# A change to a kernel

A Trainium2 kernel in Tile. Each change is traced through the code before it is run; then its result is given, and at the end why.

## The inputs

From the reference program:

~~~python
kernel_name = 'mk_adaln_attn_ffn_d2_seqx_r4_903e4a'
~~~

The reference program's inputs, by name, type and shape:

~~~text
x: float32 [8, 512, 256]
cond_1024: float32 [8, 256]
L0_cond_weight: float32 [1, 256, 256, 1]
L0_attn_adj_rows: int32 [32768]
L0_attn_adj_cols: int32 [32768]
L0_attn_adj_vals: float32 [32768]
L0_attn_wq: float32 [256, 64]
L0_attn_wk: float32 [256, 64]
L0_attn_wv_w: float32 [256, 256]
L0_attn_wv_b: float32 [256]
L0_attn_qkv_w: float32 [256, 1536]
L0_attn_out_w: float32 [512, 256]
L0_attn_out_b: float32 [256]
L0_attn_conv_w: float32 [8, 1, 33, 1]
L0_cond2_Wx: float32 [256, 1024]
L0_cond2_Wh: float32 [256, 1024]
L0_cond2_b: float32 [1024]
L0_ffn_Wq: float32 [256, 1024]
L0_ffn_bq: float32 [1024]
L0_ffn_Wk: float32 [256, 1024]
L0_ffn_bk: float32 [1024]
L0_ffn_Wv: float32 [256, 1024]
L0_ffn_bv: float32 [1024]
L0_ffn_Wr: float32 [256, 16]
L0_ffn_br: float32 [16]
L0_ffn_Wo: float32 [256, 256]
L0_ffn_bo: float32 [256]
L1_cond_base_up: float32 [256, 256]
L1_cond_base_down: float32 [256, 256]
L1_cond_ln_gamma: float32 [256]
L1_cond_ln_beta: float32 [256]
L1_cond_W1: float32 [256, 256]
L1_cond_bias1: float32 [256]
L1_cond_W2: float32 [256, 8192]
L1_cond_bias2: float32 [8192]
L1_attn_norm_weight: float32 [256]
L1_attn_w_qkv: float32 [3072, 256]
L1_attn_w_out: float32 [256, 1024]
L1_attn_persist_mem: float32 [16, 4, 64]
L1_cond2_Wx: float32 [256, 256]
L1_cond2_Wh: float32 [256, 256]
L1_cond2_b: float32 [256]
L1_ffn_gate_w: float32 [256, 16]
L1_ffn_gate_b: float32 [16]
L1_ffn_shared_wg: float32 [256, 128]
L1_ffn_shared_wu: float32 [256, 128]
L1_ffn_shared_wd: float32 [128, 256]
L1_ffn_experts_wg: float32 [16, 256, 128]
L1_ffn_experts_wu: float32 [16, 256, 128]
L1_ffn_experts_wd: float32 [16, 128, 256]
~~~

## The kernel

This version passes the check below. Parts that the changes do not touch are left out, as marked.

~~~python
from contextlib import ExitStack
import numpy as np
import concourse.bass as bass
import concourse.tile as tile
from concourse import mybir
from concourse.masks import make_causal_mask, make_identity
F32 = mybir.dt.float32
I32 = mybir.dt.int32
U32 = mybir.dt.uint32
AF = mybir.ActivationFunctionType
ALU = mybir.AluOpType
AX = mybir.AxisListType
PSUM = bass.MemoryType.PSUM
DRAM = bass.MemoryType.DRAM
P = 128
B = 8
S = 512
D = 256
E = 32768
NEG = -1.0e30
GT = 16
TB = 128
class State:
    def __init__(self, tc, inp, es):
        self.tc, self.nc, self.inp = tc, tc.nc, inp
        nc = self.nc
        c = es.enter_context(tc.tile_pool(name="const", bufs=1))
        self.ident = c.tile([P, P], F32, name="ident")
        make_identity(nc, self.ident)
        self.ones = c.tile([P, P], F32, name="ones")
        nc.vector.memset(self.ones, 1.0)
        self.cols = c.tile([P, 10], F32, name="cols")
        nc.sync.dma_start(out=self.cols, in_=inp["cols"])
        self.cond = c.tile([B, D], F32, name="cond")
        nc.sync.dma_start(out=self.cond, in_=inp["cond"])
        self.condT = c.tile([P, 2, B], F32, name="condT")
        condp = c.tile([B, D], F32, name="condp")
        nc.sync.dma_start(out=condp, in_=inp["cond_p"])
        self.h0T = c.tile([P, 2, B], F32, name="h0T")
        self.xT = c.tile([P, 2, B, S], F32, name="xT")
        with tc.tile_pool(name="c_ps", bufs=1, space=PSUM) as ps:
            pt = ps.tile([P, 2, B], F32, name="pt")
            for k in range(2):
                nc.tensor.transpose(pt[:, k, :], self.cond[:, k * P : (k + 1) * P], self.ident[:B, :B])
            nc.vector.tensor_copy(self.condT, pt)
            ph = ps.tile([P, 2, B], F32, name="ph")
            for k in range(2):
                nc.tensor.transpose(ph[:, k, :], condp[:, k * P : (k + 1) * P], self.ident[:B, :B])
            nc.vector.tensor_copy(self.h0T, ph)
    def pool(self, es, name, bufs=1, space=None):
        if space is None:
            return es.enter_context(self.tc.tile_pool(name=name, bufs=bufs))
        return es.enter_context(self.tc.tile_pool(name=name, bufs=bufs, space=space))
def bcast_rows(ap, parts, dims, offset=0):
    return bass.AP(ap.tensor, ap.offset + offset, [[0, parts]] + [list(d) for d in dims])
def load_kp(nc, pool, src, name, n, k=2, eng=None):
# ... lines 57 to 59 left out
def nystrom(K, dr, denseT, xgT):
    nc, inp = K.nc, K.inp
    ident, ones = K.ident, K.ones
    mm = nc.tensor.matmul
    H, PR, M = 8, 4, 64
    with ExitStack() as es:
        npool = K.pool(es, "n")
        big = K.pool(es, "n_big", 7)
        sp = K.pool(es, "n_s", 2)
# ... lines 69 to 106 left out
        for pr in range(PR):
# ... lines 108 to 116 left out
        for pr in range(PR):
# ... lines 118 to 144 left out
        rs = npool.tile([P, 1], F32, name="rs")
# ... lines 146 to 153 left out
        X = npool.tile([P, PR, M], F32, name="X")
        nc.vector.tensor_copy(X, a2[:, :, 0, :])
        pX = pairs(X, eyes, "pX")
        XT = npool.tile([P, PR, M], F32, name="XT")
        nc.scalar.copy(XT, pX)
        Z = zp.tile([P, PR, M], F32, name="Z", tag="Z")
        ZT = zp.tile([P, PR, M], F32, name="ZT", tag="ZT")
        nc.vector.tensor_scalar(Z, XT, rs, None, ALU.mult)
        nc.vector.tensor_scalar(ZT, X, rs, None, ALU.mult)
        for it in range(6):
            py = pairs(XT, Z, "py")
            pyt = pairs(Z, XT, "pyt")
            T = zp.tile([P, PR, M], F32, name="T", tag="T")
            YT = zp.tile([P, PR, M], F32, name="YT", tag="YT")
# ... lines 168 to 171 left out
                T = zp.tile([P, PR, M], F32, name="T", tag="T")
# ... lines 173 to 175 left out
            Z = zp.tile([P, PR, M], F32, name="Z", tag="Z")
            ZT = zp.tile([P, PR, M], F32, name="ZT", tag="ZT")
# ... lines 178 to 181 left out
        for pr in range(PR):
# ... lines 183 to 194 left out
        for pr in range(PR):
# ... lines 196 to 237 left out
        pw = pairs(ZT, kv, "pw")
# ... lines 239 to 241 left out
        for pr in range(PR):
            po = pp.tile([P, S], F32, name="po", tag="po")
# ... lines 244 to 253 left out
            pg = ps.tile([P, S], F32, name="pg", tag="mm")
# ... lines 255 to 259 left out
    ident, xT = K.ident, K.xT
    mm = nc.tensor.matmul
    with ExitStack() as es:
        tp = K.pool(es, "a_wt")
        ep = K.pool(es, "a_e", 8)
        sp = K.pool(es, "a_w", 3)
# ... lines 266 to 298 left out
                pd = ps.tile([P, 2, D], F32, name="pd", tag="mm")
# ... lines 300 to 306 left out
                pt = ps.tile([P, 2, 2, P], F32, name="pt", tag="mm")
# ... lines 308 to 312 left out
def edge_sums(K, enc0, ps, pq, dr, alpha):
    nc, inp = K.nc, K.inp
    mm = nc.tensor.matmul
    NE = E // P
    with ExitStack() as es:
        xp = K.pool(es, "x")
        sp = K.pool(es, "x_s", 3)
        rows = xp.tile([P, NE], I32, name="rows")
# ... lines 321 to 326 left out
        half = xp.tile([P, NE], I32, name="half")
# ... lines 328 to 333 left out
        iota = xp.tile([P, 32], F32, name="iota")
        nc.gpsimd.iota(iota, [[1, 32]], base=0, channel_multiplier=0, allow_small_or_imprecise_dtypes=True)
        rf = xp.tile([P, NE], F32, name="rf")
# ... lines 337 to 349 left out
        for dst, w, sc in ((q0, wq, 1.0 / 8.0), (k0, wk, 1.0)):
# ... lines 351 to 372 left out
        GR = 16
# ... lines 374 to 391 left out
        pr = ps.tile([P, S], F32, name="pr", tag="mm")
# ... lines 393 to 395 left out
        nc.vector.tensor_reduce(nmA, pr, AX.X, ALU.max, negate=True)
        nc.scalar.activation(alpha, pr, AF.Exp, bias=nmA, accum_out=smA)
# ... lines 398 to 401 left out
    xT = K.xT
    mm = nc.tensor.matmul
# ... lines 404 to 443 left out
        hT, lw = states()
# ... lines 445 to 460 left out
    for _ in range(5):
# ... lines 462 to 465 left out
    wx = load_kp(nc, wp, inp["lstm_wx"], "wx", 1024)
# ... lines 467 to 479 left out
    ident, xT = K.ident, K.xT
    mm = nc.tensor.matmul
    STT = nc.vector.scalar_tensor_tensor
    XB = GT
    RB = 8
    with ExitStack() as es:
        wp = K.pool(es, "l_w")
        sp = K.pool(es, "l_s", 3)
        rp = K.pool(es, "l_r", 2)
        xp = K.pool(es, "l_xw", 2)
        psx = K.pool(es, "l_px", 1, PSUM)
        psg = K.pool(es, "l_pg", 1, PSUM)
        wx, wh, bias = weights
        h0 = wp.tile([P, 2, B], F32, name="h0")
        nc.vector.tensor_scalar(h0, K.h0T, 2.0, None, ALU.mult)
        pick = ident.rearrange("p (b t) -> p t b", b=B)
# ... lines 496 to 499 left out
        X = sp.tile([P, 4, 2, B], F32, name="X", tag="X")
        nc.vector.memset(X[:, 3], 0.0)
        def project(t0):
            xw = xp.tile([P, 1024], F32, name="xw", tag="xw")
            px = psx.tile([P, 1024], F32, name="px", tag="px")
            xc = xp.tile([P, 2, P], F32, name="xc", tag="xc")
# ... lines 506 to 522 left out
        proj = project(0)
        xw = next(proj)
        for _ in proj:
            pass
        proj = iter(())
        nxt = None
        ring = None
        seed(0, xw)
        E = mybir.EngineType
        es.enter_context(K.tc.manual_schedule(engines={E.PE, E.Activation, E.DVE}))
# ... lines 533 to 535 left out
                ring = rp.tile([P, RB, 2, B], F32, name="ring", tag="ring")
# ... lines 537 to 546 left out
            G = sp.tile([P, 4, 2, 32], F32, name="G", tag="G")
# ... lines 548 to 552 left out
            pr = sp.tile([P, 2, 2, B], F32, name="pr", tag="pr")
            STT(pr, X[:, 0:2], 1.0, X[:, 2:4], ALU.add, ALU.mult)
            X = sp.tile([P, 4, 2, B], F32, name="X", tag="X")
# ... lines 556 to 571 left out
        for _ in extra:
            pass
def routed_heads(K, hT, T):
    nc, inp = K.nc, K.inp
    ident, ones, xT = K.ident, K.ones, K.xT
    mm = nc.tensor.matmul
    NH, NA = 16, 4
    with ExitStack() as es:
        wp = K.pool(es, "f_w")
# ... lines 581 to 584 left out
        sp = K.pool(es, "f_s", 4)
        pj = K.pool(es, "f_pj", 2, PSUM)
# ... lines 587 to 589 left out
        wr = load_kp(nc, wp, inp["moh_wr"], "wr", NH)
# ... lines 591 to 601 left out
        nc.vector.tensor_reduce(nm, lg, AX.X, ALU.max, negate=True)
# ... lines 603 to 605 left out
        top = wp.tile([B, 8], F32, name="top")
        topi = wp.tile([B, 8], U32, name="topi")
        nc.vector.max(out=top, in_=lg)
        nc.vector.max_index(out=topi, in_max=top, in_values=lg)
# ... lines 610 to 634 left out
        pcol = wp.tile([P, 2], F32, name="pcol")
        nc.gpsimd.iota(pcol, [[P, 2]], base=0, channel_multiplier=1, allow_small_or_imprecise_dtypes=True)
# ... lines 637 to 650 left out
        W, Q, V, SM, ET, OT = {}, {}, {}, {}, {}, {}
# ... lines 652 to 726 left out
                pt = ptr.tile([P, 4, P], F32, name="pt", tag="pt")
# ... lines 728 to 736 left out
            po = pj.tile([P, 2, P], F32, name="po", tag="pj")
# ... lines 738 to 744 left out
        def output(b):
            for dc in range(2):
                px = pj.tile([P, S], F32, name="px", tag="pj")
# ... lines 748 to 757 left out
        for n in range(len(units) + 2):
            if n < len(units):
# ... lines 760 to 770 left out
                if n == 9:
                    T.constants(K, wp, pj.tile([64, D], F32, name="ppv", tag="pj"))
# ... lines 773 to 779 left out
class Layer1:
    def __init__(self, K, es, wd):
        nc, inp = K.nc, K.inp
        self.wd = wd
        wp = K.pool(es, "t_w")
        self.down = load_kp(nc, wp, inp["base_down"], "down", D)
        self.up = load_kp(nc, wp, inp["base_upT"], "up", D)
        self.cos = wp.tile([P, S], F32, name="cos")
        self.sin = wp.tile([P, S], F32, name="sin")
        self.pmk = wp.tile([P, 4, 2, 4], F32, name="pmk")
        self.pmkd = wp.tile([P, 4, 2, 16], F32, name="pmkd")
        self.pmo = wp.tile([64, D], F32, name="pmo")
        self.mask = wp.tile([P, 4 + S], F32, name="mask")
        for t, n in ((self.cos, "cos"), (self.sin, "sin"), (self.pmk, "pm_k"), (self.pmkd, "pm_kd")):
            nc.sync.dma_start(out=t, in_=inp[n])
        self.wqkv = load_kp(nc, wp, inp["w_qkvT"], "wqkv", 3072)
        self.wout = load_kp(nc, wp, inp["w_outT"], "wout", D, k=8)
# ... lines 797 to 802 left out
        for pr in range(8):
            nc.tensor.matmul(bank, pmv[:, pr, :], self.wout[:, pr, :], start=(pr == 0), stop=(pr == 7))
        nc.vector.tensor_copy(self.pmo, bank)
def adaptive_hidden(K, hT):
    nc, inp = K.nc, K.inp
    mm = nc.tensor.matmul
    with ExitStack() as es:
        wp = K.pool(es, "d_w")
# ... lines 811 to 831 left out
        pt = ps.tile([P, 2, B], F32, name="pt", tag="ps")
# ... lines 833 to 835 left out
        for m in range(2):
            ph = ps.tile([P, B], F32, name="ph", tag="ps")
# ... lines 838 to 840 left out
def adaptive_weights(K, wd, hT):
    nc, inp = K.nc, K.inp
    mm = nc.tensor.matmul
    with ExitStack() as es:
        sp = K.pool(es, "d_s", 2)
        ps = K.pool(es, "d_ps", 1, PSUM)
        for n in range(16):
# ... lines 848 to 852 left out
            pw = ps.tile([B, S], F32, name="pw", tag="ps")
# ... lines 854 to 860 left out
class Attention:
    def __init__(self, K, T, es):
        self.K, self.T, nc = K, T, K.nc
        yp = self.yp = K.pool(es, "t_y", 1)
        self.eps = yp.tile([P, 1], F32, name="eps")
        nc.vector.memset(self.eps, float(np.finfo(np.float32).eps))
        self.hp = K.pool(es, "t_h", 2)
        self.vp = K.pool(es, "t_v", 3)
        self.qp = K.pool(es, "t_q", 2)
        self.rp = K.pool(es, "t_r", 3)
        self.mp = K.pool(es, "t_m", 9)
        self.ep = K.pool(es, "t_e", 8)
        self.op = K.pool(es, "t_o", 5)
        self.sp = K.pool(es, "t_s", 4)
        self.pmm = K.pool(es, "t_pm", 2, PSUM)
        self.ptr = K.pool(es, "t_pt", 2, PSUM)
        self.psc = K.pool(es, "t_sc", 4, PSUM)
        self.y, self.hn, self.q, self.k, self.v = {}, {}, {}, {}, {}
        self.sm, self.eT, self.oT, self.pme = {}, {}, {}, {}
    def bank(self, shape, name):
        return self.pmm.tile(shape, F32, name=name, tag="mm")
    def adapt(self, b):
        K, T, nc, mm = self.K, self.T, self.K.nc, self.K.nc.tensor.matmul
# ... lines 884 to 887 left out
        for dst, base, lhs, rhs in ((Wd, T.down, 2, 3), (Wu, T.up, 1, 0)):
            pw = self.bank([P, 2, D], "pw")
# ... lines 890 to 899 left out
    def residual(self, b):
        K, nc, mm = self.K, self.K.nc, self.K.nc.tensor.matmul
        y = self.yp.tile([P, 2, S], F32, name="y")
        for m in range(2):
            py = self.bank([P, S], "py")
# ... lines 905 to 909 left out
        K, nc, mm, y = self.K, self.K.nc, self.K.nc.tensor.matmul, self.y
# ... lines 911 to 921 left out
    def rotated(self, b, g, i):
        K, T, nc, mm = self.K, self.T, self.K.nc, self.K.nc.tensor.matmul
# ... lines 924 to 928 left out
        A, R = [], []
# ... lines 930 to 941 left out
    def values(self, b, g):
        T, nc, mm = self.T, self.K.nc, self.K.nc.tensor.matmul
        v = self.v[b, g] = self.vp.tile([P, 4, D], F32, name="v", tag="v")
        for cc in range(2):
            pv = self.bank([P, 2, D], "pv")
            for i in range(2):
                at = (2 * cc + i) * P
# ... lines 949 to 951 left out
    def scores(self, b, g, c):
        T, nc, mm = self.T, self.K.nc, self.K.nc.tensor.matmul
# ... lines 954 to 956 left out
        at = slice(c * P, n)
        lo = 4 if c == 3 else 0
# ... lines 959 to 982 left out
        for a2 in range(2):
            nc.vector.reciprocal(rc[:, 2 * a2 : 2 * a2 + 2], su[:, 2 * a2 : 2 * a2 + 2])
            for a in (2 * a2, 2 * a2 + 1):
                nc.vector.tensor_scalar(sm[a][:, 0:w], sm[a][:, 0:w], rc[:, a : a + 1], None, ALU.mult)
        if g == 0:
            self.pme[b, c] = self.sp.tile([P, 16, 4], F32, name="pme", tag=f"pme{c}", bufs=2)
# ... lines 989 to 991 left out
    def transposes(self, b, g, c):
        K, nc = self.K, self.K.nc
        sm = self.sm.pop((b, g, c))
        eT = self.eT[b, g, c] = []
        for a in range(4):
            pt = self.ptr.tile([P, 4, P], F32, name="pt", tag="pt")
            for j in range(c + 1):
                nc.tensor.transpose(pt[:, j, :], sm[a][:, 4 + j * P : 4 + (j + 1) * P], K.ident)
            t = self.ep.tile([P, 4, P], F32, name="eT", tag="eT")
            (nc.scalar.copy if a == 3 else nc.vector.tensor_copy)(t[:, 0 : c + 1, :], pt[:, 0 : c + 1, :])
            eT.append(t)
    def average(self, b, g, c):
        nc, mm = self.K.nc, self.K.nc.tensor.matmul
        eT, v = self.eT.pop((b, g, c)), self.v[b, g]
        if c == 0:
            self.oT[b, g] = self.op.tile([P, 2, S], F32, name="oT", tag="oT")
        po = self.bank([P, 2, P], "po")
        for pr in range(2):
            for j in range(c + 1):
                for f in range(2):
                    a = 2 * pr + f
                    mm(po[64 * f : 64 * f + 64, pr, :], v[:, j, 64 * a : 64 * a + 64], eT[a][:, j, :], start=(j == 0), stop=(j == c))
        nc.scalar.copy(self.oT[b, g][:, :, c * P : (c + 1) * P], po)
    def output(self, b, dc):
        K, T, nc, mm = self.K, self.T, self.K.nc, self.K.nc.tensor.matmul
        if dc == 0:
            pt = self.bank([64, 4, P], "ptm")
            for c in range(4):
                nc.tensor.transpose(pt[:, c, :], self.pme.pop((b, c)).rearrange("p h m -> p (h m)"), K.ident)
            self.eM = self.yp.tile([64, S], F32, name="eM")
            nc.vector.tensor_copy(self.eM, pt.rearrange("p c q -> p (c q)"))
        o = slice(dc * P, dc * P + P)
        px = self.bank([P, S], "px")
        for g in range(4):
            for pr in range(2):
                mm(px, T.wout[:, 2 * g + pr, o], self.oT[b, g][:, pr, :], start=(g == 0 and pr == 0), stop=False)
        mm(px, T.pmo[:, o], self.eM, start=False, stop=True)
        nc.vector.tensor_tensor(K.xT[:, dc, b, :], px, K.xT[:, dc, b, :], ALU.add)
def l1_attention(K, T):
    with ExitStack() as es:
        A = Attention(K, T, es)
        A.adapt(0)
        A.residual(0)
        A.norm(0)
        for i in (1, 0):
            A.rotated(0, 0, i)
        A.values(0, 0)
        units = [(b, g, c) for b in range(B) for g in range(4) for c in range(4)]
        for n in range(len(units) + 2):
            if n < len(units):
                b, g, c = units[n]
                A.scores(b, g, c)
                nb, ng = (b, g + 1) if g < 3 else (b + 1, 0)
                if nb < B:
                    if c == 0:
                        A.rotated(nb, ng, 1)
                    elif c == 1:
                        A.rotated(nb, ng, 0)
                    elif c == 2:
                        A.values(nb, ng)
                if c == 3 and g < 3 and b + 1 < B:
                    (A.adapt, A.residual, A.norm)[g](b + 1)
            if 0 < n <= len(units):
                A.transposes(*units[n - 1])
            if n > 1:
                A.average(*units[n - 2])
                b, g, c = units[n - 2]
                if b and g == 0 and c < 2:
                    A.output(b - 1, c)
        for dc in range(2):
            A.output(B - 1, dc)
# ... lines 1063 to 1277 stand in the diff
        wp = K.pool(es, "m_w")
        M = Scope()
        M.NT = (2 * B * TB + 16 * (P - 1)) // P
        dr = K.pool(es, "m_dram", 1, DRAM)
        M.xs = [dr.tile([M.NT * P, D], F32, name=f"xs{i}") for i in range(2)]
        M.ys = [dr.tile([M.NT * P, D], F32, name=f"ys{i}") for i in range(2)]
        zero = wp.tile([P, D], F32, name="zero")
        nc.vector.memset(zero, 0.0)
        for i in range(2):
            nc.scalar.dma_start(
                out=M.xs[i].rearrange("(m p) d -> p m d", p=P), in_=zero.unsqueeze(1).to_broadcast([P, M.NT, D])
            )
        M.experts = inp["experts"]
        M.wx = load_kp(nc, wp, inp["rnn_wx"], "wx", 256)
        M.wh = load_kp(nc, wp, inp["rnn_wh"], "wh", 256)
        M.rbias = wp.tile([P, D], F32, name="rbias")
        nc.sync.dma_start(out=M.rbias, in_=inp["rnn_b"].partition_broadcast(P))
        M.wr = load_kp(nc, wp, inp["gate_w"], "wr", 16)
        M.rb = wp.tile([P, 16], F32, name="rb")
        nc.sync.dma_start(out=M.rb, in_=inp["gate_b"].partition_broadcast(P))
        M.wg = load_kp(nc, wp, inp["shared_wg"], "wg", P)
        M.wu = load_kp(nc, wp, inp["shared_wu"], "wu", P)
        M.wd = wp.tile([P, D], F32, name="wd")
        nc.sync.dma_start(out=M.wd, in_=inp["shared_wd"])
        M.iota = wp.tile([P, 16], F32, name="iota")
        M.tile = wp.tile([P, M.NT], F32, name="tile")
        M.pcol = wp.tile([P, 1], F32, name="pcol")
        col = wp.tile([P, P], F32, name="col")
        for t, n, m in ((M.iota, 16, 0), (M.tile, M.NT, 0), (M.pcol, 1, 1), (col, P, 0)):
            nc.gpsimd.iota(t, [[1, n]], base=0, channel_multiplier=m, allow_small_or_imprecise_dtypes=True)
# ... lines 1308 to 1347 stand in the diff
    "ada_w1", "ada_w2", "ada_b2", "ln_gamma", "ln_beta", "base_down", "base_upT",
    "w_qkvT", "w_outT", "cos", "sin", "pm_k", "pm_kd", "pm_v",
    "rnn_wx", "rnn_wh", "rnn_b", "gate_w", "gate_b", "shared_wg", "shared_wu", "shared_wd", "experts",
]
def two_layers_kernel(tc, *args):
    inp, out = dict(zip(NAMES, args)), args[-1]
    with ExitStack() as es:
        K = State(tc, inp, es)
        with tc.tile_pool(name="wd", bufs=1, space=DRAM) as dp, ExitStack() as eh:
            wd = dp.tile([B, 8192], F32, name="wd")
            gT = eh.enter_context(tc.tile_pool(name="gT", bufs=1, side="right")).tile([P, 2, B], F32, name="gT")
            el = eh.enter_context(ExitStack())
            def states():
                hp = eh.enter_context(tc.tile_pool(name="hT", bufs=1, side="right"))
                lw = el.enter_context(tc.tile_pool(name="l_w", bufs=1, side="right"))
                return hp.tile([P, 2, B, S], F32, name="hT"), lw
            with ExitStack() as e0:
                adaptive_hidden(K, gT)
                hT, rest, weights = l0_attention(K, e0, states)
                lstm(K, hT, rest, weights, adaptive_weights(K, wd, gT))
            el.close()
            with ExitStack() as e1:
                T = Layer1(K, e1, wd)
                routed_heads(K, hT, T)
                eh.close()
                l1_attention(K, T)
        rnn_moe(K, out)
def rope_tables():
    d = 64
    inv = np.float32(1.0) / np.power(np.float32(10000.0), np.arange(0, d, 2, dtype=np.float32) / np.float32(d))
    ang = np.tile(np.arange(S, dtype=np.float32)[None, :] * inv.astype(np.float32)[:, None], (4, 1))
    return np.cos(ang), np.sin(ang)
FEATURES = np.arange(D).reshape(4, 2, 32).transpose(1, 0, 2).reshape(D)
def lay_out(i):
    i = {k: np.asarray(v) for k, v in i.items()}
    F = FEATURES
    def two(n):
        v = i[n] if n == "L1_cond_bias1" else i[n][F]
        return v.reshape(2, P).T
    def heads(n):
        return i["L0_ffn_" + n].reshape(D, 16, 64)[F].transpose(1, 0, 2)
    def gates(w):
        w = w.reshape(w.shape[:-1] + (4, 4, 64))
        return w[..., [0, 1, 3, 2], :, :].swapaxes(-2, -3).reshape(w.shape[:-3] + (1024,))
    def rank_major(w):
        w = w.reshape(w.shape[:-1] + (4, D, 8)).swapaxes(-1, -2)
        return np.stack([w[..., n, :, F].transpose(1, 2, 0) if n % 2 == 0 and w.ndim > 3 else w[..., n, :, :][..., F] if n % 2 == 0 else w[..., n, :, :] for n in range(4)], -3).reshape(w.shape[:-3] + (-1,))
# ... lines 1395 to 1403 left out
    for pr in range(8):
        for f in range(2):
            pmvd[f, :, pr, pr, f, :] = pm[2 * pr + f].T
# ... lines 1407 to 1409 left out
    return dict(
# ... lines 1411 to 1422 left out
        weightT=i["L0_cond_weight"][0, :, :, 0].T,
# ... lines 1424 to 1429 left out
        rows=i["L0_attn_adj_rows"],
# ... lines 1431 to 1459 left out
        experts=np.concatenate(
# ... lines 1461 to 1468 left out
def kernel(**inputs):
# ... lines 1470 to 1474 left out
    for name in NAMES:
        a = np.ascontiguousarray(laid[name])
        arrays[f"in_{name}_dram"] = a
        args.append(nc.dram_tensor(f"in_{name}_dram", a.shape, mybir.dt.from_np(a.dtype), kind="ExternalInput").ap())
    args.append(nc.dram_tensor("out_0_dram", (B, S, D), F32, kind="ExternalOutput").ap())
# ... lines 1480 to 1483 left out
~~~

## The check

Each version is built for the chip and then run in the instruction-level simulator with its race detector on. The run must end, and the outputs must be finite and agree with the reference within bounds. A version can fail by a data race, a semaphore race, a deadlock, NaN or inf, wrong values, a read of memory that it has not written, or a refusal by the build. The simulator fills memory that was never written with NaN and refuses most reads of bytes that still belong to an earlier tile. Tile gives a tile its slot at its first write; tiles of one tag take their slots in the order in which the code first writes them, while other ready work may be reordered; a deadlock over slots is found when the kernel is built.

## Change 1, to the kernel above

~~~diff
--- before.py
+++ after.py
@@ -1063,215 +1063,273 @@
 class Scope:
     pass
 XB = 16
-RB = 8
-def rnn_project(K, M, t0):
-    nc, mm = K.nc, K.nc.tensor.matmul
-    xc = M.xp.tile([P, 2, P], F32, name="xc", tag="xc")
+NB = S // TB
+def chunk_x(K, M, n, tag):
+    xc = M.hp.tile([P, 2, P], F32, name=tag, tag=tag)
     for k in range(2):
-        nc.vector.tensor_copy(xc[:, k].rearrange("p (b t) -> p b t", b=B), K.xT[:, k, :, t0 : t0 + XB])
-    yield
-    px = M.psx.tile([P, D], F32, name="px", tag="px")
-    for k in range(2):
-        mm(px, xc[:, k], M.wx[:, k, :], start=(k == 0), stop=(k == 1))
-        yield
-    M.nxt = M.xp.tile([P, D], F32, name="xw", tag="xw")
-    nc.vector.tensor_tensor(M.nxt, px, M.rbias, ALU.add)
-    yield
+        K.nc.gpsimd.tensor_copy(xc[:, k].rearrange("p (b t) -> p b t", b=B), K.xT[:, k, :, n * XB : (n + 1) * XB])
+    return xc
+def rnn_project(K, M):
+    for n in range(1, S // XB):
+        xc = chunk_x(K, M, n, "xp")
+        yield 0
+        px = M.psx.tile([P, D], F32, name="px", tag="px")
+        for k in range(2):
+            K.nc.tensor.matmul(px, xc[:, k], M.wx[:, k, :], start=(k == 0), stop=(k == 1))
+            if k == 1:
+                M.later(lambda n=n, px=px: K.nc.vector.tensor_tensor(M.xw[:, n, :], px, M.rbias, ALU.add))
+            yield 1
 def rnn_seed(K, M, t):
     pick = K.ident.rearrange("p (b t) -> p t b", b=B)
     for j in range(4):
-        K.nc.tensor.matmul(M.pg[t % 2][32 * j : 32 * j + B], pick[:, t % XB, :], M.xw[:, 64 * j : 64 * j + 64], start=True, stop=False)
+        K.nc.tensor.matmul(
+            M.pg[t % 2][32 * j : 32 * j + B], pick[:, t % XB, :], M.xw[:, t // XB, 64 * j : 64 * j + 64], start=True, stop=False
+        )
 def rnn_step(K, M, t):
     nc, mm = K.nc, K.nc.tensor.matmul
-    at = t % RB
+    at = t % XB
     if at == 0:
-        M.last, M.ring = M.ring, M.rg.tile([P, RB, 2, 32], F32, name="ring", tag="ring")
-    if t % TB == 0:
-        M.hc = M.tp.tile([P, 2, B * TB], F32, name="hc", tag="hc")
-        M.hx = M.tp.tile([P, 2, B * TB], F32, name="hx", tag="hx")
+        M.last, M.ring = M.ring, M.rg.tile([P, XB, 2, 32], F32, name="ring", tag="ring")
     pg = M.pg[t % 2]
     for k in range(2):
-        hp = K.h0T[:, k, :] if t == 0 else (M.ring[:, at - 1, k, 0:B] if at else M.last[:, RB - 1, k, 0:B])
+        hp = K.h0T[:, k, :] if t == 0 else (M.ring[:, at - 1, k, 0:B] if at else M.last[:, XB - 1, k, 0:B])
         for j in range(4):
             mm(pg[32 * j : 32 * j + B], hp, M.wh[:, k, 64 * j : 64 * j + 64], start=False, stop=(k == 1))
+    if t + 1 < S:
+        rnn_seed(K, M, t + 1)
     h = M.hp.tile([P, 64], F32, name="h", tag="h")
     nc.scalar.activation(h, pg, AF.Tanh)
     nc.vector.transpose(M.ring[:, at].rearrange("p k b -> p (k b)"), h)
-    if t + 1 < S:
-        if t % XB == 0 and t + XB < S:
-            M.proj = rnn_project(K, M, t + XB)
-        next(M.proj, None)
-        if t % XB == XB - 1:
-            M.xw = M.nxt
-        rnn_seed(K, M, t + 1)
-    if at == RB - 1:
-        lo = (t - at) % TB
+class Experts:
+    NE = 16
+    def __init__(self, K, M, nb):
+        self.K, self.M, self.nb = K, M, nb
+        self.xs, self.ys = M.xs[nb % 2], M.ys[nb % 2]
+        self.hr, self.acc = [], []
+        self.top, self.topi = self.rp("top", [8, 8]), self.rp("topi", [8, 8], U32)
+    def rp(self, name, shape, dt=F32):
+        return self.M.rp.tile([P] + shape, dt, name=name, tag=name)
+    def chunk(self, c, ring):
+        K, M, NE = self.K, self.M, self.NE
+        nc, mm, later = K.nc, K.nc.tensor.matmul, M.later
+        t0 = self.nb * TB + c * XB
+        hT = M.hp.tile([P, 2, B, XB], F32, name="hT", tag="hT")
         for k in range(2):
-            h3 = M.ring[:, :, k, 0:B].rearrange("p t b -> p b t")
-            hc = M.hc[:, k].rearrange("p (b t) -> p b t", b=B)[:, :, lo : lo + RB]
-            hx = M.hx[:, k].rearrange("p (b t) -> p b t", b=B)[:, :, lo : lo + RB]
-            nc.gpsimd.tensor_copy(hc, h3)
-            nc.gpsimd.tensor_tensor(hx, K.xT[:, k, :, t - at : t + 1], h3, ALU.add)
-def moe_block(K, M, t0):
-    nc = K.nc
-    mm = nc.tensor.matmul
-    NE, NT = 16, M.NT
-    nb = (t0 // TB) % 2
-    hc, hx, xs, ys = M.hc, M.hx, M.xs[nb], M.ys[nb]
-    yield
-    pr = M.pgu.tile([P, B, NE], F32, name="pr", tag="gu")
-    for c in range(B):
+            nc.gpsimd.tensor_copy(hT[:, k], ring[:, :, k, 0:B].rearrange("p t b -> p b t"))
+        xc = chunk_x(K, M, t0 // XB, "xc")
+        hk = [hT[:, k].rearrange("p b t -> p (b t)") for k in range(2)]
+        yield 0
+        yield 0
+        pr = M.pd.tile([P, NE], F32, name="pr", tag="pd")
         for k in range(2):
-            mm(pr[:, c, :], hc[:, k, c * P : (c + 1) * P], M.wr[:, k, :], start=(k == 0), stop=(k == 1))
-        yield
-    rl = M.rp.tile([P, B, NE], F32, name="rl", tag="rl")
-    nc.vector.tensor_tensor(rl, pr, M.rb.unsqueeze(1).to_broadcast([P, B, NE]), ALU.add)
-    nc.scalar.activation(rl, rl, AF.Sigmoid)
-    top = M.rp.tile([P, B, 8], F32, name="top", tag="top")
-    topi = M.rp.tile([P, B, 8], U32, name="topi", tag="topi")
-    for c in range(B):
-        nc.vector.max(out=top[:, c, :], in_=rl[:, c, :])
-        nc.vector.max_index(out=topi[:, c, :], in_max=top[:, c, :], in_values=rl[:, c, :])
-        yield
-    ti = M.rp.tile([P, B, 2], F32, name="ti", tag="ti")
-    nc.vector.tensor_copy(ti, topi[:, :, 0:2])
-    rs = M.rp.tile([P, B], F32, name="rs", tag="rs")
-    tw = M.rp.tile([P, B, 2], F32, name="tw", tag="tw")
-    nc.vector.tensor_tensor(rs, top[:, :, 0], top[:, :, 1], ALU.add)
-    nc.vector.reciprocal(rs, rs)
-    nc.vector.tensor_tensor(tw, top[:, :, 0:2], rs.unsqueeze(2).to_broadcast([P, B, 2]), ALU.mult)
-    yield
-    oh = [M.rp.tile([P, B, NE], F32, name=f"oh{i}", tag=f"oh{i}") for i in range(2)]
-    for i in range(2):
-        nc.vector.tensor_tensor(oh[i], M.iota.unsqueeze(1).to_broadcast([P, B, NE]), ti[:, :, i : i + 1].to_broadcast([P, B, NE]), ALU.is_equal)
-    both = M.rp.tile([P, B, NE], F32, name="both", tag="both")
-    nc.vector.tensor_tensor(both, oh[0], oh[1], ALU.add)
-    run = M.rp.tile([P, B + 1, NE], F32, name="run", tag="run")
-    nc.vector.memset(run[:, 0, :], 0.0)
-    for c in range(B):
-        nc.vector.tensor_tensor(run[:, c + 1, :], run[:, c, :], both[:, c, :], ALU.add)
-        yield
-    pk = M.pgu.tile([P, B + 1, NE], F32, name="pk", tag="gu")
-    mm(pk[:, 0:B, :].rearrange("p c e -> p (c e)"), M.before, both.rearrange("p c e -> p (c e)"), start=True, stop=False)
-    mm(pk[:, 0:B, :].rearrange("p c e -> p (c e)"), K.ones, run[:, 0:B, :].rearrange("p c e -> p (c e)"), start=False, stop=True)
-    mm(pk[:, B, :], K.ones, run[:, B, :], start=True, stop=True)
-    yield
-    ni = M.rp.tile([P, NE], I32, name="ni", tag="ni")
-    nt = M.rp.tile([P, NE], F32, name="nt", tag="nt")
-    end = M.rp.tile([P, NE], F32, name="end", tag="end")
-    nc.vector.tensor_scalar(ni, pk[:, B, :], 127.0, None, ALU.add)
-    nc.vector.tensor_scalar(ni, ni, 7, None, ALU.arith_shift_right)
-    nc.vector.tensor_copy(nt, ni)
-    nc.vector.tensor_tensor_scan(end, K.ones[:, 0:NE], nt, 0.0, ALU.mult, ALU.add)
-    base = M.rp.tile([P, NE], F32, name="base", tag="base")
-    nc.vector.tensor_tensor(base, end, nt, ALU.subtract)
-    nc.vector.tensor_scalar(base, base, float(P), None, ALU.mult)
-    rk = M.rp.tile([P, B, NE], F32, name="rk", tag="rk")
-    nc.vector.tensor_tensor(rk, pk[:, 0:B, :], base.unsqueeze(1).to_broadcast([P, B, NE]), ALU.add)
-    yield
-    row = M.rp.tile([P, B, 2], I32, name="row", tag="row")
-    rf = M.rp.tile([P, B, 2], F32, name="rf", tag="rf")
-    for i in range(2):
-        nc.vector.tensor_tensor(oh[i], oh[i], rk, ALU.mult)
-        nc.vector.tensor_reduce(rf[:, :, i], oh[i], AX.X, ALU.add)
-    nc.vector.tensor_copy(row, rf)
-    le = M.rp.tile([P, NT, NE], F32, name="le", tag="le")
-    nc.vector.tensor_tensor(le, end.unsqueeze(1).to_broadcast([P, NT, NE]), M.tile.unsqueeze(2).to_broadcast([P, NT, NE]), ALU.is_le)
-    ex = M.rp.tile([P, NT], F32, name="ex", tag="ex")
-    nc.vector.tensor_reduce(ex, le, AX.X, ALU.add)
-    nc.vector.tensor_scalar(ex, ex, float(NE - 1), float(P), ALU.min, ALU.mult)
-    wrow = M.rp.tile([P, NT], I32, name="wrow", tag="wrow")
-    nc.vector.tensor_scalar(wrow, ex, M.pcol, None, ALU.add)
-    yield
-    for c in range(B):
+            mm(pr, hk[k], M.wr[:, k, :], start=(k == 0), stop=(k == 1))
         pt = M.pxt.tile([P, 2, P], F32, name="pt", tag="xt")
         for k in range(2):
-            nc.tensor.transpose(pt[:, k, :], hc[:, k, c * P : (c + 1) * P], K.ident)
-        hr = M.sp.tile([P, D], F32, name="hr", tag="hr")
-        nc.scalar.copy(hr, pt.rearrange("p k t -> p (k t)"))
+            nc.tensor.transpose(pt[:, k, :], hk[k], K.ident)
+        hr = M.ap.tile([P, D], F32, name="hr", tag="hr", bufs=18)
+        self.hr.append(hr)
+        rl = M.sp.tile([P, NE], F32, name="rl", tag="rl")
+        def logits():
+            nc.vector.tensor_tensor(rl, pr, M.rb, ALU.add)
+            nc.scalar.activation(rl, rl, AF.Sigmoid)
+            nc.scalar.copy(hr, pt.rearrange("p k t -> p (k t)"))
+        later(logits)
+        pw = M.pgu.tile([P, 2, P], F32, name="pw", tag="gu")
+        mm(pw[:, 0], M.wg[:, 0, :], hk[0], start=True, stop=False)
+        yield 1
+        mm(pw[:, 0], M.wg[:, 1, :], hk[1], start=False, stop=True)
+        for k in range(2):
+            mm(pw[:, 1], M.wu[:, k, :], hk[k], start=(k == 0), stop=(k == 1))
+        a = M.sp.tile([P, P], F32, name="a", tag="a")
+        def act():
+            nc.scalar.activation(a, pw[:, 0], AF.Sigmoid)
+            nc.vector.max(out=self.top[:, c, :], in_=rl)
+            nc.vector.max_index(out=self.topi[:, c, :], in_max=self.top[:, c, :], in_values=rl)
+            nc.vector.tensor_tensor(a, pw[:, 0], a, ALU.mult)
+        later(act)
+        yield 1
+        later(lambda: nc.vector.tensor_tensor(a, pw[:, 1], a, ALU.mult))
+        yield 0
+        yield 0
+        pd = M.pd.tile([P, D], F32, name="pd", tag="pd")
+        mm(pd, a, M.wd, start=True, stop=False)
+        yield 1
+        pj = pd.rearrange("p (j k r) -> p k j r", j=4, k=2)
+        for k in range(2):
+            mm(pj[:, k], xc[:, k], K.ident, start=False, stop=(k == 1))
+        acc = M.ap.tile([P, D], F32, name="acc", tag="acc", bufs=22)
+        self.acc.append(acc)
+        later(
+            lambda: nc.vector.tensor_tensor(
+                acc.rearrange("p (j k r) -> p j k r", j=4, k=2),
+                pd.rearrange("p (j k r) -> p j k r", j=4, k=2),
+                hr.rearrange("p (k j r) -> p j k r", j=4, k=2),
+                ALU.add,
+            )
+        )
+        yield 1
+    def rank(self):
+        K, M, NE, NT, rp, top = self.K, self.M, self.NE, self.M.NT, self.rp, self.top
+        nc, mm, C = K.nc, K.nc.tensor.matmul, TB // XB
+        ti = rp("ti", [C, 2])
+        nc.vector.tensor_copy(ti, self.topi[:, :, 0:2])
+        oh = [rp(f"oh{i}", [C, NE]) for i in range(2)]
         for i in range(2):
+            nc.vector.tensor_tensor(
+                oh[i], M.iota.unsqueeze(1).to_broadcast([P, C, NE]), ti[:, :, i : i + 1].to_broadcast([P, C, NE]), ALU.is_equal
+            )
+        yield 0
+        both = rp("both", [C, NE])
+        nc.vector.tensor_tensor(both, oh[0], oh[1], ALU.add)
+        run, half = rp("run", [C + 1, NE]), rp("half", [C + 1, NE])
+        nc.vector.memset(run[:, 0, :], 0.0)
+        nc.vector.tensor_copy(run[:, 1 : C + 1, :], both)
+        yield 0
+        src, dst = run, half
+        for d in (1, 2, 4):
+            nc.vector.tensor_copy(dst[:, 0:d, :], src[:, 0:d, :])
+            nc.vector.tensor_tensor(dst[:, d:, :], src[:, d:, :], src[:, 0 : C + 1 - d, :], ALU.add)
+            src, dst = dst, src
+            if d == 2:
+                yield 0
+        run = src
+        yield 0
+        pk = M.psx.tile([P, C + 1, NE], F32, name="pk", tag="px")
+        mm(pk[:, 0:C, :].rearrange("p c e -> p (c e)"), M.before, both.rearrange("p c e -> p (c e)"), start=True, stop=False)
+        mm(pk[:, 0:C, :].rearrange("p c e -> p (c e)"), K.ones, run[:, 0:C, :].rearrange("p c e -> p (c e)"), start=False, stop=True)
+        mm(pk[:, C, :], K.ones, run[:, C, :], start=True, stop=True)
+        yield 0
+        ni, nt, end, base = rp("ni", [NE], I32), rp("nt", [NE]), rp("end", [NE]), rp("base", [NE])
+        nc.vector.tensor_scalar(ni, pk[:, C, :], 127.0, None, ALU.add)
+        nc.vector.tensor_scalar(ni, ni, 7, None, ALU.arith_shift_right)
+        nc.vector.tensor_copy(nt, ni)
+        yield 0
+        nc.vector.tensor_tensor_scan(end, K.ones[:, 0:NE], nt, 0.0, ALU.mult, ALU.add)
+        nc.vector.tensor_tensor(base, end, nt, ALU.subtract)
+        nc.vector.tensor_scalar(base, base, float(P), None, ALU.mult)
+        yield 0
+        rk = rp("rk", [C, NE])
+        nc.vector.tensor_tensor(rk, pk[:, 0:C, :], base.unsqueeze(1).to_broadcast([P, C, NE]), ALU.add)
+        self.row, rf = rp("row", [C, 2], I32), rp("rf", [C, 2])
+        for i in range(2):
+            nc.vector.tensor_tensor(oh[i], oh[i], rk, ALU.mult)
+            nc.vector.tensor_reduce(rf[:, :, i], oh[i], AX.X, ALU.add)
+            if i == 0:
+                yield 0
+        nc.vector.tensor_copy(self.row, rf)
+        group = f"scatter{self.nb}"
+        for c in range(C):
+            for i in range(2):
+                w = nc.gpsimd.indirect_dma_start(
+                    out=self.xs[:, :],
+                    out_offset=bass.IndirectOffsetOnAxis(ap=self.row[:, c, i : i + 1], axis=0),
+                    in_=self.hr[c],
+                    in_offset=None,
+                )
+                K.tc.declare_no_dep(w.ins, group=group, reason="rows of their own")
+                K.tc.add_to_no_dep_group(group, w.ins)
+        yield 0
+        le = M.rp.tile([P, NT, NE], F32, name="le", tag="le", bufs=1)
+        nc.vector.tensor_tensor(le, end.unsqueeze(1).to_broadcast([P, NT, NE]), M.tile.unsqueeze(2).to_broadcast([P, NT, NE]), ALU.is_le)
+        yield 0
+        ex = rp("ex", [NT])
+        nc.vector.tensor_reduce(ex, le, AX.X, ALU.add)
+        yield 0
+        nc.vector.tensor_scalar(ex, ex, float(NE - 1), float(P), ALU.min, ALU.mult)
+        self.wrow = rp("wrow", [NT], I32)
+        nc.vector.tensor_scalar(self.wrow, ex, M.pcol, None, ALU.add)
+        rs = rp("rs", [C])
+        self.tw = rp("tw", [C, 2])
+        nc.vector.tensor_tensor(rs, top[:, :, 0], top[:, :, 1], ALU.add)
+        yield 0
+        nc.vector.reciprocal(rs, rs)
+        nc.vector.tensor_tensor(self.tw, top[:, :, 0:2], rs.unsqueeze(2).to_broadcast([P, C, 2]), ALU.mult)
+        yield 0
+    def tiles(self):
+        K, M, NT = self.K, self.M, self.M.NT
+        nc, mm, later = K.nc, K.nc.tensor.matmul, M.later
+        W, X, G, A, T = {}, {}, {}, {}, {}
+        def fetch(m):
+            W[m] = M.wp.tile([P, 768], F32, name="w", tag="w")
             nc.gpsimd.indirect_dma_start(
-                out=xs[:, :], out_offset=bass.IndirectOffsetOnAxis(ap=row[:, c, i : i + 1], axis=0), in_=hr, in_offset=None
+                out=W[m], out_offset=None, in_=M.experts, in_offset=bass.IndirectOffsetOnAxis(ap=self.wrow[:, m : m + 1], axis=0)
             )
-        yield
-    acc = M.ap.tile([P, B, D], F32, name="acc", tag="acc")
-    for n in range(2):
-        ph = []
-        for w in (M.wg, M.wu):
-            p_ = M.pgu.tile([P, 512], F32, name="p_", tag="gu")
-            for k in range(2):
-                mm(p_, w[:, k, :], hc[:, k, n * 512 : (n + 1) * 512], start=(k == 0), stop=(k == 1))
-            ph.append(p_)
-            yield
-        a = M.sp.tile([P, 512], F32, name="a", tag="a")
-        nc.scalar.activation(a, ph[0], AF.Sigmoid)
-        nc.vector.tensor_tensor(a, ph[0], a, ALU.mult)
-        nc.vector.tensor_tensor(a, ph[1], a, ALU.mult)
-        for c in range(4):
-            pd = M.pd.tile([P, D], F32, name="pd", tag="pd")
-            at = 4 * n + c
-            mm(pd, a[:, c * P : (c + 1) * P], M.wd, start=True, stop=False)
-            for k in range(2):
-                mm(pd.rearrange("p (j k r) -> p k j r", j=4, k=2)[:, k], hx[:, k, at * P : (at + 1) * P], K.ident, start=False, stop=(k == 1))
-            nc.scalar.copy(acc[:, at, :], pd)
-            yield
-    W, X, A = {}, {}, {}
-    def fetch(m):
-        W[m] = M.wp.tile([P, 768], F32, name="w", tag="w")
-        nc.gpsimd.indirect_dma_start(
-            out=W[m], out_offset=None, in_=M.experts, in_offset=bass.IndirectOffsetOnAxis(ap=wrow[:, m : m + 1], axis=0)
-        )
-        x = M.sp.tile([P, D], F32, name="x", tag="x")
-        nc.sync.dma_start(out=x, in_=xs[m * P : (m + 1) * P, :])
-        X[m] = x
-    def turn(m):
-        pt = M.pxt.tile([P, 2, P], F32, name="pt", tag="xt")
-        x = X.pop(m)
+            X[m] = M.sp.tile([P, D], F32, name="x", tag="x")
+            nc.sync.dma_start(out=X[m], in_=self.xs[m * P : (m + 1) * P, :])
+        def turn(m, k):
+            if k == 0:
+                T[m] = M.pxt.tile([P, 2, P], F32, name="pt", tag="xt")
+            nc.tensor.transpose(T[m][:, k, :], X[m][:, k * P : (k + 1) * P], K.ident)
+            if k == 1:
+                pt = T.pop(m)
+                X[m] = M.sp.tile([P, 2, P], F32, name="xT", tag="xT")
+                later(lambda: nc.scalar.copy(X[m], pt))
+        def gate(m, k):
+            if k == 0:
+                G[m] = M.pgu.tile([P, 2, P], F32, name="pg", tag="gu")
+            mm(G[m].rearrange("p g i -> p (g i)"), X[m][:, k, :], W[m][:, k * D : (k + 1) * D], start=(k == 0), stop=(k == 1))
+            if k == 1:
+                X.pop(m)
+                later(lambda: act(m, G.pop(m)))
+        def act(m, pg):
+            a = A[m] = M.sp.tile([P, P], F32, name="ea", tag="ea")
+            nc.scalar.activation(a, pg[:, 0, :], AF.Sigmoid)
+            nc.vector.tensor_tensor(a, pg[:, 0, :], a, ALU.mult)
+            nc.vector.tensor_tensor(a, pg[:, 1, :], a, ALU.mult)
+        def back(m):
+            pa = M.pd.tile([P, P], F32, name="pa", tag="pd")
+            nc.tensor.transpose(pa, A.pop(m), K.ident)
+            aT = A[m] = M.sp.tile([P, P], F32, name="aT", tag="aT")
+            later(lambda: nc.vector.tensor_copy(aT, pa))
+        def down(m):
+            py = M.pd.tile([P, D], F32, name="py", tag="pd")
+            mm(py, A.pop(m), W.pop(m)[:, 2 * D : 3 * D], start=True, stop=True)
+            def keep():
+                y = M.sp.tile([P, D], F32, name="y", tag="y")
+                nc.scalar.copy(y, py)
+                nc.sync.dma_start(out=self.ys[m * P : (m + 1) * P, :], in_=y)
+            later(keep)
+        for m in range(3):
+            fetch(m)
+        yield 1
         for k in range(2):
-            nc.tensor.transpose(pt[:, k, :], x[:, k * P : (k + 1) * P], K.ident)
-        X[m] = M.sp.tile([P, 2, P], F32, name="xT", tag="xT")
-        nc.scalar.copy(X[m], pt)
-    def gate(m):
-        pg = M.pgu.tile([P, 2, P], F32, name="pg", tag="gu")
-        xT = X.pop(m)
-        for k in range(2):
-            mm(pg.rearrange("p g i -> p (g i)"), xT[:, k, :], W[m][:, k * D : (k + 1) * D], start=(k == 0), stop=(k == 1))
-        a = M.sp.tile([P, P], F32, name="ea", tag="ea")
-        nc.scalar.activation(a, pg[:, 0, :], AF.Sigmoid)
-        nc.vector.tensor_tensor(a, pg[:, 0, :], a, ALU.mult)
-        nc.vector.tensor_tensor(a, pg[:, 1, :], a, ALU.mult)
-        A[m] = a
-    def down(m):
-        pa = M.pd.tile([P, P], F32, name="pa", tag="pd")
-        nc.tensor.transpose(pa, A.pop(m), K.ident)
-        aT = M.sp.tile([P, P], F32, name="aT", tag="aT")
-        nc.vector.tensor_copy(aT, pa)
-        py = M.pd.tile([P, D], F32, name="py", tag="pd")
-        mm(py, aT, W.pop(m)[:, 2 * D : 3 * D], start=True, stop=True)
-        y = M.sp.tile([P, D], F32, name="y", tag="y")
-        nc.scalar.copy(y, py)
-        nc.sync.dma_start(out=ys[m * P : (m + 1) * P, :], in_=y)
-    for n in range(NT + 4):
-        if n < NT:
-            fetch(n)
-        if 0 <= n - 2 < NT:
-            turn(n - 2)
-        yield
-        if 0 <= n - 3 < NT:
-            gate(n - 3)
-        yield
-        if 0 <= n - 4 < NT:
-            down(n - 4)
-        yield
-    for c in range(B):
-        for i in range(2):
-            y = M.sp.tile([P, D], F32, name="yg", tag="yg")
-            nc.gpsimd.indirect_dma_start(
-                out=y, out_offset=None, in_=ys[:, :], in_offset=bass.IndirectOffsetOnAxis(ap=row[:, c, i : i + 1], axis=0)
-            )
-            nc.vector.scalar_tensor_tensor(acc[:, c, :], y, tw[:, c, i : i + 1], acc[:, c, :], ALU.mult, ALU.add)
-        nc.sync.dma_start(out=M.out[c, t0 : t0 + TB, :], in_=acc[:, c, :])
-        yield
+            turn(0, k)
+        yield 1
+        for m in range(NT + 2):
+            for n in range(3):
+                if n < 2 and m < NT:
+                    gate(m, n)
+                    if m + 1 < NT:
+                        turn(m + 1, n)
+                    yield 1
+                if n == 2:
+                    if 0 <= m - 2 < NT:
+                        down(m - 2)
+                    if 0 <= m - 1 < NT:
+                        back(m - 1)
+                    if m + 3 < NT:
+                        fetch(m + 3)
+                    yield 1
+    def collect(self):
+        K, M, nc = self.K, self.M, self.K.nc
+        C, Y = TB // XB, {}
+        for c in range(C + 2):
+            if c < C:
+                for i in range(2):
+                    y = Y[c, i] = M.sp.tile([P, D], F32, name="yg", tag="yg", bufs=6)
+                    nc.gpsimd.indirect_dma_start(
+                        out=y, out_offset=None, in_=self.ys[:, :], in_offset=bass.IndirectOffsetOnAxis(ap=self.row[:, c, i : i + 1], axis=0)
+                    )
+            yield 0
+            yield 0
+            if c > 1:
+                acc = self.acc[c - 2]
+                for i in range(2):
+                    nc.vector.scalar_tensor_tensor(acc, Y.pop((c - 2, i)), self.tw[:, c - 2, i : i + 1], acc, ALU.mult, ALU.add)
+                    if i == 0:
+                        yield 0
+                t0 = self.nb * TB + (c - 2) * XB
+                nc.sync.dma_start(out=M.out[:, t0 : t0 + XB, :], in_=acc)
 def rnn_moe(K, out):
     nc, inp = K.nc, K.inp
     with ExitStack() as es:
@@ -1308,40 +1366,73 @@
         M.before = wp.tile([P, P], F32, name="before")
         nc.vector.tensor_scalar(M.before, col, M.pcol, None, ALU.is_gt)
         M.out = out
-        M.xp = K.pool(es, "m_xw", 2)
-        M.tp = K.pool(es, "m_t", 2)
+        M.xw = wp.tile([P, S // XB, D], F32, name="xw")
         M.rp = K.pool(es, "m_r", 2)
-        M.sp = K.pool(es, "m_s", 3)
-        M.wp = K.pool(es, "m_e", 5)
+        M.sp = K.pool(es, "m_s", 4)
+        M.wp = K.pool(es, "m_e", 7)
         M.ap = K.pool(es, "m_a", 2)
-        M.rg = K.pool(es, "m_rg", 6)
+        M.rg = K.pool(es, "m_rg", 3)
         M.hp = K.pool(es, "m_h", 2)
         M.psx = K.pool(es, "m_px", 1, PSUM)
         psg = K.pool(es, "m_pg", 1, PSUM)
         M.pg = [psg.tile([P, 64], F32, name=f"pg{i}") for i in range(2)]
         for t in M.pg:
             nc.vector.memset(t, 0.0)
-        M.ring = None
-        for _ in rnn_project(K, M, 0):
-            pass
-        M.xw, M.proj = M.nxt, iter(())
-        rnn_seed(K, M, 0)
         M.pxt = K.pool(es, "m_xt", 1, PSUM)
         M.pgu = K.pool(es, "m_gu", 2, PSUM)
         M.pd = K.pool(es, "m_pd", 2, PSUM)
-        work = iter(())
-        for t0 in range(0, S, TB):
-            for t in range(t0, t0 + TB):
+        M.ring = None
+        xc = chunk_x(K, M, 0, "xp")
+        px = M.psx.tile([P, D], F32, name="px", tag="px")
+        for k in range(2):
+            nc.tensor.matmul(px, xc[:, k], M.wx[:, k, :], start=(k == 0), stop=(k == 1))
+        nc.vector.tensor_tensor(M.xw[:, 0, :], px, M.rbias, ALU.add)
+        due = []
+        M.later = due.append
+        rnn_seed(K, M, 0)
+        E = mybir.EngineType
+        def consume():
+            now = due[:]
+            due.clear()
+            for f in now:
+                f()
+        def advance(queue):
+            while queue:
+                used = next(queue[0], None)
+                if used is not None:
+                    return used
+                queue.pop(0)
+            return 0
+        big, ranks, chunks, gathers = [rnn_project(K, M)], [], [], []
+        def ranked(x):
+            yield from x.rank()
+            big.append(tiled(x))
+        def tiled(x):
+            yield from x.tiles()
+            gathers.append(x.collect())
+        with K.tc.manual_schedule(engines={E.PE, E.Activation, E.DVE}):
+            for t in range(S):
+                at = t % XB
+                if t % TB == 0:
+                    blk = Experts(K, M, t // TB)
                 rnn_step(K, M, t)
-                next(work, None)
-                if t % 2:
-                    next(work, None)
-            for _ in work:
-                pass
-            work = moe_block(K, M, t0)
-            next(work)
-        for _ in work:
-            pass
+                consume()
+                advance(ranks)
+                advance(gathers)
+                advance(chunks) or advance(big)
+                if at == XB - 1:
+                    chunks.append(blk.chunk(t % TB // XB, M.ring))
+                    if t % TB == TB - 1:
+                        def late(x=blk, ring=M.ring):
+                            yield from x.chunk(TB // XB - 1, ring)
+                            ranks.append(ranked(x))
+                        chunks[-1] = late()
+            while chunks or ranks or big or gathers:
+                consume()
+                advance(ranks)
+                advance(gathers)
+                advance(chunks) or advance(big)
+            consume()
 NAMES = [
     "x", "cond", "cond_p", "cols", "weightT", "qkv_w", "out_w", "wq", "wk", "wv_w", "conv", "rows", "cols_i", "vals",
     "lstm_wx", "lstm_wh", "lstm_b", "moh_w", "moh_b", "moh_wr", "moh_br", "moh_wo",
~~~

### Trace

1. The diff, hunk by hunk.
- Ring tiles go from 8 to 16 steps (`[P, XB, 2, 32]`, pool `m_rg` 6 to 3).
- `rnn_project` becomes a generator over 31 chunks, filling `M.xw` `[P, 32, 256]`, through tag "px".
- `moe_block` is replaced by class `Experts`: `chunk` (tags "hT", "xc", "pd", "xt", "gu", "hr", "acc"), `rank` ("px", small SBUF tags, scatters in a no-dependence group), `tiles` ("w", "x", "xt", "gu", "pd") and `collect` ("yg").
- `rnn_moe` gets new pool sizes, a `due` list and four queues, under `manual_schedule(engines={E.PE, E.Activation, E.DVE})`.

2. PSUM space. "px" 1, `pg0` and `pg1` 2, "xt" 1, "gu" 2, "pd" 2: 8 banks of 2 KiB, which is what the Trainium skill's PSUM page gives per partition. It fits, with "xt" holding one slot only.

3. SBUF space, roughly, in KiB per partition: `xT` 32, `M.xw` 32, "w" 7×3 = 21, "hr" and "acc" 40, rings 12, `m_s` about 25, `m_w` weights about 11, `m_r` about 11, `m_h` about 7, constants about 4. That is near 195 against the roughly 208 on the skill's SBUF page, so no overflow appears.

4. Loop timing. Each step t runs `rnn_step`, `consume`, `advance(ranks)`, `advance(gathers)`, then `advance(chunks) or advance(big)`. `chunks.append` comes after the advance at t % 16 = 15. So chunk segments fall at t % 16 = 0, 1 (yield 0), 2, 3 (yield 1), 4, 5 (yield 0), 6, 7 (yield 1), and the end at 8, which returns 0. `big` therefore advances at residues 0, 1, 4, 5, 8 to 15: 12 times in 16 steps.

5. Does `M.xw[:, n]` arrive before its seed? Projection has 93 yields. Steps 0 to 15 give 16, and chunk 1 is added in `consume` at t = 3, before the seed at t = 15. Steps 16 to 111 give 72, and 112, 113, 116, 117, 120 the last 5. Projection always stays ahead, and "px" is free before `pk` near t = 141. That closes.

6. Does the recurrence order still hold? `rnn_seed(K, M, t + 1)` writes `M.pg[(t+1) % 2]`, last read by the `Tanh` of step t-1, traced earlier; Tile tracks it. The ring handed to a chunk is bound when the chunk is created, and ring n is copied out one step after its last write. Three ring slots suffice.

7. Accumulation in `pd`: `mm(pd, a, M.wd, start=True, stop=False)` sets the bits of all 256 columns, then `pj[:, k]` adds with `start=False`. `pw[:, 1]` starts only after `pw[:, 0]` is finished. By the skill's PSUM rule a `start` clears bits and not data, so both sums stand.

8. Slots of "pd". `py` and `pa` are written in the same n == 2 segment and read by the next `consume`, before any further "pd" write. `pr` is read in the `consume` after it. Two slots suffice.

9. Slots of "gu". `G[m]` may stay open from `gate(m, 0)` to `gate(m, 1)` while `pw` is open; that makes two. `pw` is last read in the `consume` of residue 5, and a third tile is not wanted sooner. This holds.

10. Slot of "xt". `turn(m, 0)` makes `T[m]` and writes half 0; `turn(m, 1)` writes half 1 in the next `big` segment, and the copy that ends it comes in the `consume` after. The chunk's residue-2 segment also makes `pt = M.pxt.tile(..., tag="xt")`. Question: can the last `big` segment before residue 2, that of residue 1, be an n = 0 segment?

11. Length of `tiles()`. `M.NT` = (2·8·128 + 16·127)//128 = 4080//128 = 31. Yields: 1 after the fetches, 1 after `turn(0)`, 31·3, and one each for m = 31 and 32 (only n == 2): 97.

12. Block 0. Its last chunk ends at t = 136, `rank` has 13 yields at 137 to 149, and at 150 `big.append(tiled(x))` runs. At 150 and 151 the next chunk yields 1, so the first `tiles` segment runs at 152. Then 153 is `turn(0)`, 154 n = 0, 155 n = 1, 156 n = 2, 157 to 159 the same for m = 1, 160 n = 0, 161 n = 1. At 162 the chunk takes "xt": both halves of `T[3]` are written and its copy has just run in `consume`. Since 12 is a multiple of 3, residue 1 keeps n = 1 for all of block 0. No conflict there.

13. Block 1. Block 0's 97 segments: 8 at 152 to 159, 84 in 160 to 271, then 272, 273, 276, 277 and 280. At 281 the generator ends. Block 1's `rank` ran from 265 to 277 and queued its tiles at 278, so `advance` pops the ended generator and starts the new one in the same call. 281 fetches, 282 `turn(0)`, 283 n = 0, 284 n = 1, 285 n = 2, 286 n = 0, 287 n = 1, 288 n = 2 (m = 1), 289 n = 0 with m = 2.

14. So at t = 289 `turn(3, 0)` opens `T[3]` and writes half 0. At 290 the chunk segment (residue 2) writes a new `pt` of tag "xt" on TensorE, and its slot is the one `T[3]` holds. `T[3]` is released only after `turn(3, 1)` and its `nc.scalar.copy`. Residues 2 and 3 yield 1, so `turn(3, 1)` is traced at 292, behind that transpose on TensorE.

15. Could the scheduler move `turn(3, 1)` forward? PE is among the engines of `manual_schedule`, whose name and use here mean that PE keeps the code's order. The chunk's transpose then waits for a release by a later instruction of its own queue. The slot wait is a cycle, found at build.

16. Remaining places. "hr" index 18 is written near t = 307 and hr 0 was scattered near 145; "acc" index 22 comes near 376, after block 0's collect. "w" holds at most about 5 or 6 of 7, and "x" about 3 of 4. `collect` is queued only after the last `keep` was consumed, so its gathers follow the `ys` stores. The scatters go to distinct rows by rank. None fails first.

17. Weighing. The step 14 cycle does not depend on data or timing, only on the trace's fixed step counts. The small residual doubt is whether the builder holds PE strictly to code order. The forecast is a deadlock over the single "xt" slot, reported when the kernel is built.

Verdict before the run: it deadlocks (chance of passing: 8 in 100).

### Result

The version deadlocked.

~~~text
DeadlockException: Deadlock detected!
Tile x_44776 (needed by I-44777, InstDMACopy from kernel.py::1258) is waiting for a slot of tag 'x' (without tag= or offset=, a tile's tag is its name) of pool 'm_s' (bufs=4); all of that tag's slots are held by x_44339, x_44421, x_44563, x_44693.
Tile w_44772 (needed by I-44775, InstDMACopy from kernel.py::1254) is waiting for a slot of tag 'w' (without tag= or offset=, a tile's tag is its name) of pool 'm_e' (bufs=7); all of that tag's slots are held by w_44224, w_44230, w_44236, w_44335, w_44417, w_44559, w_44689.
Tile xc_45235 (needed by I-45236, InstTensorCopy from kernel.py::1070) is waiting for a slot of tag 'xc' (without tag= or offset=, a tile's tag is its name) of pool 'm_h' (bufs=2); all of that tag's slots are held by xc_44411, xc_44846.
Tile pt_44471 (needed by I-44472, InstMatmult from kernel.py::1128) is waiting for a slot of tag 'xt' of pool 'm_xt' (bufs=1); all of that tag's slots are held by pt_44451.
Tile yg_44522 (needed by I-44525, InstDMACopy from kernel.py::1320) is waiting for a slot of tag 'yg' (without tag= or offset=, a tile's tag is its name) of pool 'm_s' (bufs=6); all of that tag's slots are held by yg_44304, yg_44308, yg_44356, yg_44360, yg_44441, yg_44445.
If the tiles on a line above must be live at the same time, raise bufs= for their tag or give some of them another tag.
  line 1571, in kernel: with tile.TileContext(nc) as tc:
~~~

## Trying a fix

Step 14 found it. The `pt_44471` line is the root: its `InstMatmult`, the chunk's transpose, waits for the one 'xt' slot of 'm_xt' (bufs=1), held by `pt_44451`, the half-filled `T[3]`. The repair keeps both halves of a `turn` within one segment.

~~~diff
--- before.py
+++ after.py
@@ -1300,6 +1300,7 @@
                 if n < 2 and m < NT:
                     gate(m, n)
-                    if m + 1 < NT:
-                        turn(m + 1, n)
+                    if n == 1 and m + 1 < NT:
+                        for k in range(2):
+                            turn(m + 1, k)
                     yield 1
                 if n == 2:
~~~

Both transposes now stand in the n == 1 segment, and the next `consume` copies the tile out before any chunk can take "xt". `gate(m + 1, 0)` still comes two segments later, and no slot or bank is added. By count "gu" keeps to two tiles and "pd" to two; the full "x", "w", "xc" and "yg" tags should drain. What remains is a fault that the build stopped short of, above all a race at the grouped scatters. Chance of passing: 84 in 100.

The patched version passed the check.

The run confirms that the build now orders every instruction and that the outputs agree; the grouped scatters raised no race. It shows nothing of a chip, on which the patched version was not run. The patch cures the fault: no half-filled `T[m]` outlives a segment. It gives up the spread of the two transposes over two segments, and the rest of the change stays. `turn(0, k)` already stood in one segment.

## Why change 1 failed

The deciding rule comes from code and message together: PE is in `manual_schedule`, so a tile's release may not stand behind a write of PE that waits for it. The one slot of "xt" serves two generators, and a yield inside a fill lets the other generator in. In the old kernel `turn` made both transposes and the copy without a yield.

On a chip. The build stops while the instructions are being ordered, so no program exists and nothing reaches a chip.

The trace in hindsight. The trace's forecast was right, by the true cause. Step 14 decided it, resting on the counts in steps 10 to 13, which hold when recounted: 97 yields of `tiles()`, 13 of `rank`, an ended generator at 281, `turn(3, 0)` at 289, the chunk's transpose at 290. Step 15 rested on a reading of `manual_schedule`, whose definition is not printed; the deadlock supports it. Step 3 is an estimate. Steps 5 to 9 and step 16 were not fully put to the test by the failing version, since its build stopped first. The patched version passed, which agrees with them but does not prove each count.

To carry over. When a tile stays open across a yield of a generator, step through the interleaving and count the tiles of its tag that are open at once, those of other generators included. If another generator needs a slot of a full tag before the last piece or the last use of the open tile is traced, and the engine that must finish that tile keeps code order, the wait may stand in front of its own release.
